# A change to a kernel

A Trainium2 kernel in Tile for eight cores. Each change is traced through the code before it is run; then its result is given, and at the end why.

## The inputs

From the reference program:

~~~python
kernel_name = 'mk_adaln_attn_ffn_d1_seqx_r8_ec3b6a'
~~~

The reference program's inputs, by name, type and shape, before any split over the cores:

~~~text
x: bfloat16 [8, 128, 256]
cond_2048: bfloat16 [8, 256]
L0_cond_coupling: bfloat16 [256, 256]
L0_cond_bias: bfloat16 [256]
L0_attn_qkv: bfloat16 [256, 768]
L0_attn_o_proj: bfloat16 [256, 256]
L0_attn_gamma: bfloat16 [256]
L0_attn_beta: bfloat16 [256]
L0_cond2_Wq: bfloat16 [16, 128, 8]
L0_cond2_Wk: bfloat16 [16, 128, 8]
L0_cond2_Wv: bfloat16 [16, 128, 8]
L0_cond2_Wo: bfloat16 [128, 128]
L0_ffn_w_gate_up: bfloat16 [2048, 256]
L0_ffn_w_down: bfloat16 [256, 1024]
~~~

## The kernel

This version passes the check below.

~~~python
import numpy as np
import ml_dtypes
import concourse.bass as bass
import concourse.tile as tile
from concourse import mybir
F32 = mybir.dt.float32
BF16 = mybir.dt.bfloat16
ALU = mybir.AluOpType
ACT = mybir.ActivationFunctionType
AX = mybir.AxisListType
T = 128
N = 256
H = 0.01
EPS = 0.08
AL = 0.7
BE = 0.8
KP = H * EPS
DQMAX = 0.1
GA = (-0.9753, -0.5039, -0.2423, -0.1527, -0.2281, -0.1057, -0.1073, -0.306)
GS = (-0.3691, -0.9016, -0.9312, -1.0478)
G0 = 0.7904
QMAX = 17.0
CC = H**3 / 3.0
def _tables():
    x = KP * BE
    R = 1 - x + x**2 / 2 - x**3 / 6 + x**4 / 24
    w0 = (1 - R) / x
    ps = AL / BE
    t = np.arange(T)
    Rt = R**t
    S = np.zeros((T, T))
    for tp in range(1, T):
        S[0, tp] = w0 * R ** (tp - 1) / 2
        for j in range(1, tp):
            S[j, tp] = w0 * (R ** (tp - 1 - j) + R ** (tp - j)) / 2
        S[tp, tp] = w0 / 2
    I = np.eye(T)
    L1 = -KP * H * S
    L2 = (1 - x / 2) * L1 - (KP * H / 2) * I
    L4 = (1 - x) * L1 - KP * H * I
    L = np.stack([L1, L2, L4 + L1, -L1], axis=1)
    def hl(v):
        hi = v.astype(ml_dtypes.bfloat16).astype(np.float64)
        return hi, v - hi
    rows = np.zeros((6, 3, T))
    rows[0] = 1.0
    rows[1] = -1.0
    for v, f in enumerate((0.0, 0.5, 1.0)):
        uq = 1 - (1 - f * x) * Rt
        uo = -ps * uq
        rows[2, v], rows[3, v] = hl(uq)
        rows[4, v], rows[5, v] = hl(uo)
    rows = rows[[1, 2, 3, 0, 4, 5]]
    return rows.astype(ml_dtypes.bfloat16), L.astype(ml_dtypes.bfloat16)
def input_shard_spec():
    core = ("core_a", "core_b", "hbm")
    return {"x": (core, None, None), "cond_2048": (core, None)}
def kernel(tc, ins, outs):
    nc = tc.nc
    out = outs[0]
    V, S, G, PE = nc.vector, nc.scalar, nc.gpsimd, nc.tensor
    const_cm = tc.sbuf_pool(name="const", bufs=1)
    const = const_cm.__enter__()
    psum_cm = tc.psum_pool(name="psum", bufs=1)
    psum = psum_cm.__enter__()
    cnt = [0]
    def bank(shape, dt=F32, tag="sv", bufs=None):
        bufs = {"sv": 4, "pr": 3, "dm": 1}[tag]
        cnt[0] += 1
        w = 512 if dt == F32 else 1024
        t = psum.tile([128, w], dt, name=f"{tag}{cnt[0]}", tag=tag, bufs=bufs)
        n = int(np.prod(shape[1:]))
        v = t[0 : shape[0], 0:n]
        if len(shape) == 3:
            v = v.rearrange("p (a b) -> p a b", a=shape[1])
        return v
    def sb(shape, dt, name):
        return const.tile(shape, dt, name=name)
    rows_np, L_np = _tables()
    rows_d = nc.inline_tensor(rows_np, name="rows_tab")
    L_d = nc.inline_tensor(L_np, name="drift_tab")
    order = tc.manual_schedule()
    order.__enter__()
    rows = sb([128, N], BF16, "rows")
    xs = sb([128, N], BF16, "xs")
    q0r = sb([1, N], BF16, "q0r")
    CT = sb([128, 2, N], BF16, "CT")
    rtab = sb([128, 3, T], BF16, "rtab")
    L = sb([128, 4, T], BF16, "L")
    gb = sb([2, N], BF16, "gb")
    WT = sb([128, 6, N], BF16, "WT")
    Wop = sb([128, 2, N], BF16, "Wop")
    w2 = sb([128, 3, 8], BF16, "w2")
    Wo2 = sb([128, 128], BF16, "Wo2")
    hB = sb([128, N], BF16, "hB")
    WguT = sb([128, 2, 2048], BF16, "WguT")
    WdT = sb([128, 8, N], BF16, "WdT")
    cond = ins["cond_2048"]
    ident = sb([128, 128], BF16, "ident")
    S.preload_act_table_set("exp_and_others")
    ones = sb([128, 128], BF16, "ones")
    V.memset(rows[:], 1.0)
    V.memset(ones[:], 1.0)
    nc.scalar.dma_start_transpose(out=CT[:], in_=ins["L0_cond_coupling"][:, :])
    nc.sync.dma_start(out=q0r[:], in_=cond[0:1, :])
    nc.sync.dma_start(out=xs[:], in_=ins["x"][0])
    nc.sync.dma_start(out=rows[0:3, :], in_=cond[0:1, :].broadcast_to([3, N]))
    G.dma_start(out=rows[3:4, :], in_=ins["L0_cond_bias"][:].rearrange("(o n) -> o n", o=1))
    G.memset(rtab[:], 0.0)
    nc.sync.dma_start(out=rtab[0:6], in_=rows_d[:, :, :])
    nc.sync.dma_start(out=L[:], in_=L_d[:, :, :])
    nc.sync.dma_start_transpose(out=WT[:], in_=ins["L0_attn_qkv"][:, :])
    nc.sync.dma_start(out=gb[0:1, :], in_=ins["L0_attn_gamma"][:].rearrange("(o n) -> o n", o=1))
    nc.sync.dma_start(out=gb[1:2, :], in_=ins["L0_attn_beta"][:].rearrange("(o n) -> o n", o=1))
    nc.sync.dma_start(out=Wop[:], in_=ins["L0_attn_o_proj"][:, :].rearrange("(a p) m -> p a m", p=128))
    nc.sync.dma_start(out=w2[:, 0, :], in_=ins["L0_cond2_Wq"][1])
    nc.sync.dma_start(out=w2[:, 1, :], in_=ins["L0_cond2_Wk"][1])
    nc.sync.dma_start(out=w2[:, 2, :], in_=ins["L0_cond2_Wv"][1])
    nc.sync.dma_start(out=Wo2[:], in_=ins["L0_cond2_Wo"][:, :])
    nc.sync.dma_start(out=hB[:], in_=cond[0:1, :].broadcast_to([128, N]))
    nc.sync.dma_start_transpose(out=WguT[:], in_=ins["L0_ffn_w_gate_up"][:, :])
    nc.sync.dma_start_transpose(out=WdT[:], in_=ins["L0_ffn_w_down"][:, :])
    G.memset(ident[:], 0.0)
    G.affine_select(out=ident[:], in_=ident[:], compare_op=ALU.not_equal, fill=1.0,
                    base=0, pattern=[[-1, 128]], channel_multiplier=1)
    identn = sb([128, 128], BF16, "identn")
    cmask = sb([128, 128], BF16, "cmask")
    ident3 = sb([128, 128], BF16, "ident3")
    Pc = sb([128, 2, N], BF16, "Pc")
    onesN = sb([128, 128], BF16, "onesN")
    grate = sb([128, T], F32, "grate")
    for i, v in enumerate(GA):
        V.memset(grate[:, i * 16 : i * 16 + 16], H * v)
    gtab = sb([128, T], BF16, "gtab")
    G.memset(gtab[:], 0.0)
    G.memset(gtab[0:4, :], 1.0)
    for i, v in enumerate(GS):
        G.memset(gtab[0:3, i * 32 : i * 32 + 32], v / 3.0)
    hbias = sb([128, 1], F32, "hbias")
    V.memset(hbias[:], H)
    g0bias = sb([128, 1], F32, "g0bias")
    V.memset(g0bias[:], H * G0)
    epsb = sb([128, 1], F32, "epsb")
    V.memset(epsb[:], 1e-5)
    V.memset(onesN[:], 1.0 / N)
    V.memset(Pc[:], -1.0 / N)
    Pc3 = sb([128, 2, N], BF16, "Pc3")
    V.memset(Pc3[:], -H / (3.0 * N))
    for t in (identn, cmask, ident3):
        V.memset(t[:], 0.0)
    def diagonal(t, v):
        G.affine_select(out=t, in_=t, compare_op=ALU.not_equal, fill=v, base=0, pattern=[[-1, 128]], channel_multiplier=1)
    dm = [bank([128, 512], tag="dm")]
    def warm(n):
        for _ in range(n):
            PE.matmul(dm[0][:, 0:128], ones[:], ones[:], start=True, stop=True)
    warm(16)
    vT = sb([128, 2], F32, "vT")
    pv = bank([128, 2], tag="pr")
    for a in range(2):
        PE.matmul(pv[:, a : a + 1], q0r[:, a * 128 : a * 128 + 128], ones[0:1, 0:1], start=True, stop=True)
    def x_mm(ps, a, start=True, stop=False):
        PE.matmul(ps, xs[:, a * 128 : a * 128 + 128], ident[:], start=start, stop=stop)
    def row_mm(ps, a, v, start=False):
        PE.matmul(ps, rows[:, a * 128 : a * 128 + 128], rtab[:, v - 2, :], start=start, stop=False)
    warm(5)
    Qs = [sb([128, 2, T + 1], F32, f"Qit{i}") for i in range(2)]
    z = sb([128, 2 * T + 2], F32, "z")
    s0 = sb([128, 2], F32, "s0")
    th0 = sb([128, 2], BF16, "th0")
    A0 = sb([128, 2, T], F32, "Ast")
    S.activation(th0[:], pv, ACT.Tanh)
    S.activation(s0[:], pv, ACT.Abs)
    S.mul(Qs[0][:, :, 0:1], pv.rearrange("p (a o) -> p a o", o=1), 1.0 / H)
    for a in range(2):
        S.activation(A0[:, a, :], grate[:], ACT.Exp, scale=s0[:, a : a + 1], bias=g0bias[:])
    V.tensor_copy(vT[:], pv)
    q0 = vT[:].rearrange("p (a o) -> p a o", o=1)
    for Qt in Qs[1:]:
        G.tensor_scalar(out=Qt[:, :, 0:1], in0=q0, scalar1=1.0 / H, scalar2=0.0, op0=ALU.mult, op1=ALU.add)
    diagonal(identn[:], -1.0)
    diagonal(ident3[:], H / 3.0)
    G.affine_select(out=cmask[:], in_=cmask[:], compare_op=ALU.is_ge, fill=-1e30, base=0, pattern=[[-1, 128]], channel_multiplier=1)
    ps0 = [bank([128, T]) for _ in range(2)]
    for a in range(2):
        for k in range(2):
            PE.matmul(ps0[a], CT[:, k, a * 128 : a * 128 + 128], th0[:, k : k + 1].broadcast_to([128, T]), start=(k == 0), stop=False)
        PE.matmul(ps0[a], rows[:, a * 128 : a * 128 + 128], gtab[:], start=False, stop=False)
        x_mm(ps0[a], a, start=False, stop=True)
    for a in range(2):
        V.tensor_tensor_scan(out=Qs[0][:, a, 1:], data0=A0[:, a, :], data1=ps0[a],
                             initial=Qs[0][:, a, 0:1], op0=ALU.mult, op1=ALU.add)
    vg = sb([128, 2, 2], F32, "vg")
    M = sb([128, 2, N], BF16, "M")
    VOw = sb([128, 2, N], BF16, "VOw")
    vgb = sb([128, 2], BF16, "vgb")
    bB = sb([128, 2, 128], BF16, "bB")
    u = sb([128, 2, 128], BF16, "u")
    wqk = sb([8, 2, 128], BF16, "wqk")
    Gqk = sb([128, 128], BF16, "Gqk")
    WvR = sb([128, 16, 8], BF16, "WvR")
    WvT = sb([128, 128], BF16, "WvT")
    Wvs = sb([128, 128], BF16, "Wvs")
    Bm = sb([128, N], F32, "Bm")
    def p_gb():
        pg_ = bank([128, 2, 2], tag="pr")
        for a in range(2):
            PE.matmul(pg_[:, a, :], gb[0:2, a * 128 : a * 128 + 128], ident[0:2, 0:2], start=True, stop=True)
        def fin():
            S.copy(vg[:], pg_)
            S.copy(vgb[:], pg_[:, :, 1])
        return fin
    def p_m():
        pm = bank([128, 2, N], tag="dm")
        for a in range(2):
            for k in range(2):
                PE.matmul(pm[:, a, :], WT[:, k, a * 128 : a * 128 + 128], WT[:, 2 + k, :], start=(k == 0), stop=(k == 1))
        return [lambda a=a: S.mul(M[:, a, :], pm[:, a, :], 1.0 / 16.0) for a in range(2)]
    pvo_ = []
    def p_vo(a):
        if a == 0:
            pvo_.append(bank([128, 2, N], tag="pr"))
        for k in range(2):
            PE.matmul(pvo_[0][:, a, :], WT[:, 4 + k, a * 128 : a * 128 + 128], Wop[:, k, :], start=(k == 0), stop=(k == 1))
        return lambda: S.copy(VOw[:], pvo_[0])
    def p_u():
        pu = bank([128, 2], tag="pr")
        for m in range(2):
            for a in range(2):
                PE.matmul(pu[:, m : m + 1], M[:, a, m * 128 : m * 128 + 128], vgb[:, a : a + 1], start=(a == 0), stop=(a == 1))
        return lambda: V.tensor_copy(u[:], pu.rearrange("p (m o) -> p m o", o=1).broadcast_to([128, 2, 128]))
    def p_wqk():
        pt = bank([8, 2, 128], BF16, tag="pr")
        for i in range(2):
            PE.transpose(pt[:, i, :], w2[:, i, :], ident[:])
        return lambda: S.copy(wqk[:], pt)
    def p_g():
        pt = bank([128, 128], tag="pr")
        PE.matmul(pt, wqk[:, 0, :], wqk[:, 1, :], start=True, stop=True)
        return lambda: S.mul(Gqk[:], pt, 1.0 / (8.0**0.5))
    def p_wv():
        pt = bank([128, 128], BF16, tag="pr")
        PE.transpose(pt, WvR[:].rearrange("p g d -> p (g d)"), ident[:])
        return lambda: S.copy(WvT[:], pt)
    def p_wvs():
        pt = bank([128, 128], tag="pr")
        PE.matmul(pt, WvT[:], Wo2[:], start=True, stop=True)
        return lambda: S.copy(Wvs[:], pt)
    def p_bm():
        G.tensor_scalar(out=Bm[:], in0=hB[:], scalar1=-1.0, scalar2=1e30, op0=ALU.add, op1=ALU.mult)
    qT = {}
    def cast_T(Q, i):
        qb = sb([128, 2, T], BF16, f"qb{i}")
        G.tensor_copy(qb[:], Q[:, :, 0:T])
        return qb
    def pe_T(qb, i):
        pq = bank([128, 2, T], BF16, tag="pr")
        for a in range(2):
            PE.transpose(pq[:, a, :], qb[:, a, :], ident[:])
        qt = sb([128, 2, T], BF16, f"qT{i}")
        qT[i] = qt
        return lambda: S.copy(qt[:], pq)
    def drift_mm(ps, drift):
        for a in range(2):
            for i, l in drift:
                PE.matmul(ps[a], qT[i][:, a, :], L[:, l, :], start=False, stop=False)
    def pre(v):
        ps = [bank([128, T]) for _ in range(2)]
        for a in range(2):
            x_mm(ps[a], a)
            row_mm(ps[a], a, v)
        return ps
    def close_mm(ps, th, w, idm, between=lambda: None):
        for a in range(2):
            for k in range(2):
                PE.matmul(ps[a], CT[:, k, a * 128 : a * 128 + 128], th[:, k, :], start=False, stop=False)
            PE.matmul(ps[a], idm[:], w[:, a, :], start=False, stop=True)
            if a == 0:
                between()
    ps = pre(2)
    warm(8)
    pending = []
    Q, Qn = Qs
    Qa = [Q[:, a, 0:T] for a in range(2)]
    sp = sb([128, 2, T], F32, "spc")
    th = sb([128, 2, T], BF16, "thc")
    w = sb([128, 2, T], BF16, "wc")
    A = sb([128, 2, T], F32, "A")
    E = sb([128, 2, T], F32, "E")
    qb = sb([128, 2, T], BF16, "qb2")
    qT[2] = sb([128, 2, T], BF16, "qT2")
    pq = [bank([128, T], BF16, tag="pr") for _ in range(2)]
    S.activation(sp[:, 0, :], Qa[0], ACT.Square, scale=CC**0.5)
    S.activation(th[:, 0, :], Qa[0], ACT.Tanh, scale=H)
    S.activation(sp[:, 1, :], Qa[1], ACT.Square, scale=CC**0.5)
    S.activation(th[:, 1, :], Qa[1], ACT.Tanh, scale=H)
    G.tensor_copy(qb[:, 0, :], Qa[0])
    V.tensor_copy(qb[:, 1, :], Qa[1])
    for a in range(2):
        G.tensor_scalar(out=E[:, a, :], in0=sp[:, a, :], scalar1=-1.5, scalar2=1.0 + H / 2, op0=ALU.mult, op1=ALU.add)
    for a in range(2):
        diagonal(Pc[:, a, a * 128 : a * 128 + 128], 1.0 - 1.0 / N)
        diagonal(Pc3[:, a, a * 128 : a * 128 + 128], H / 3.0 * (1.0 - 1.0 / N))
    PE.transpose(pq[0], qb[:, 0, :], ident[:])
    PE.matmul(ps[0], CT[:, 0, 0:128], th[:, 0, :], start=False, stop=False)
    PE.transpose(pq[1], qb[:, 1, :], ident[:])
    PE.matmul(ps[1], CT[:, 0, 128:256], th[:, 0, :], start=False, stop=False)
    V.scalar_tensor_tensor(out=w[:, 0, :], in0=sp[:, 0, :], scalar=2.0, in1=Qa[0], op0=ALU.mult, op1=ALU.mult)
    V.tensor_copy(qT[2][:, 0, :], pq[0])
    V.scalar_tensor_tensor(out=w[:, 1, :], in0=sp[:, 1, :], scalar=2.0, in1=Qa[1], op0=ALU.mult, op1=ALU.mult)
    PE.matmul(ps[0], ident[:], w[:, 0, :], start=False, stop=False)
    S.copy(qT[2][:, 1, :], pq[1])
    for a in range(2):
        S.activation(A[:, a, :], sp[:, a, :], ACT.Exp, scale=-3.0, bias=hbias[:])
    PE.matmul(ps[0], qT[2][:, 0, :], L[:, 0, :], start=False, stop=False)
    for a in range(2):
        PE.matmul(ps[a], CT[:, 1, a * 128 : a * 128 + 128], th[:, 1, :], start=False, stop=(a == 0))
    PE.matmul(ps[1], qT[2][:, 1, :], L[:, 0, :], start=False, stop=False)
    PE.matmul(ps[1], ident[:], w[:, 1, :], start=False, stop=True)
    nps = pre(2)
    b = sb([128, 2, T], F32, "b")
    for a in range(2):
        V.tensor_mul(b[:, a, :], ps[a], E[:, a, :])
    for a in range(2):
        V.tensor_tensor_scan(out=Qn[:, a, 1:], data0=A[:, a, :], data1=b[:, a, :], initial=Qn[:, a, 0:1],
                             op0=ALU.mult, op1=ALU.add)
    ps = nps
    warm(8)
    pending = []
    Q = Qs[1]
    Qc = [Q[:, a, 0:T] for a in range(2)]
    Q1 = [Q[:, a, 1:] for a in range(2)]
    XA = sb([128, 2, T], F32, "XA")
    XB = sb([128, 2, T], F32, "XB")
    XC = sb([128, 2, T], F32, "XC")
    XD = sb([128, 2, T], F32, "XD")
    hQ = sb([128, 2, T], BF16, "hQ")
    Ar = sb([128, 2, T], F32, "Ar")
    qb = cast_T(Q, 3)
    Q3x = sb([128, 2, T], F32, "Q3x")
    G.tensor_scalar(out=Q3x[:], in0=Q[:, :, 1:], scalar1=3.0, scalar2=0.0, op0=ALU.mult, op1=ALU.add)
    G.tensor_tensor(out=XA[:], in0=Q3x[:], in1=Q[:, :, 0:T], op=ALU.add)
    Qa = Qc
    for k in range(4):
        sp = sb([128, 2, T], F32, f"sr{k}")
        th = sb([128, 2, T], BF16, f"tr{k}")
        w = sb([128, 2, T], BF16, f"wr{k}")
        S.activation(sp[:, 0, :], Qa[0], ACT.Square, scale=CC**0.5)
        if k == 0:
            for a in range(2):
                S.activation(th[:, a, :], Qa[a], ACT.Tanh, scale=H)
        else:
            S.activation(th[:], Qx[:], ACT.Tanh, scale=H)
        V.scalar_tensor_tensor(out=sp[:, 1, :], in0=Qa[1], scalar=CC, in1=Qa[1], op0=ALU.mult, op1=ALU.mult)
        for a in range(2):
            V.scalar_tensor_tensor(out=w[:, a, :], in0=sp[:, a, :], scalar=-H, in1=Qa[a], op0=ALU.add, op1=ALU.mult)
        if k == 0:
            drift_mm(ps, [(2, 0)])
        if k == 0:
            close_mm(ps, th, w, identn, lambda: pending.insert(0, pe_T(qb, 3)))
            sr0 = sp
            nps = pre(3)
            for e in pending:
                e()
            drift_mm(nps, [(3, 1)])
            pm0, pm1 = p_m()
            pm0()
            pending = [pm1, p_gb()]
        else:
            close_mm(ps, th, w, identn)
        if k == 1:
            nps = pre(3)
            for e in pending:
                e()
            drift_mm(nps, [(3, 1)])
            S.activation(Ar[:, 0, :], sr0[:, 0, :], ACT.Exp, scale=-3.0, bias=hbias[:])
            p_vo(0)
            pending = [p_vo(1)]
        elif k == 2:
            nps = pre(4)
            for e in pending:
                e()
            drift_mm(nps, [(3, 2), (2, 3)])
            pu_evac = p_u()
            pending = []
            dm[0] = bank([128, 512], tag="dm")
        if k < 3:
            Qx = sb([128, 2, T], F32, f"Q{k + 2}")
            for a in range(2):
                V.scalar_tensor_tensor(out=Qx[:, a, :], in0=ps[a], scalar=0.5 if k < 2 else 1.0, in1=Qc[a], op0=ALU.mult, op1=ALU.add)
            if k == 0:
                Q2 = Qx
                G.tensor_tensor(out=XB[:], in0=Q2[:], in1=XA[:], op=ALU.subtract)
            elif k == 1:
                Q3 = Qx
                Q3y = sb([128, 2, T], F32, "Q3y")
                G.tensor_scalar(out=Q3y[:], in0=Q3[:], scalar1=2.0, scalar2=0.0, op0=ALU.mult, op1=ALU.add)
                G.tensor_tensor(out=XC[:], in0=Q3y[:], in1=XB[:], op=ALU.add)
            else:
                Q4 = Qx
            Qa = [Qx[:, a, :] for a in range(2)]
            ps = nps
    S.activation(Ar[:, 1, :], sr0[:, 1, :], ACT.Exp, scale=-3.0, bias=hbias[:])
    S.preload_act_table_set("natural_log_exp_and_others")
    for a in range(2):
        G.tensor_tensor(out=XD[:, a, :], in0=Q4[:, a, :], in1=XC[:, a, :], op=ALU.add)
    dl = sb([128, 2, T], BF16, "dl")
    r = sb([128, 2, T], F32, "r")
    for a in range(2):
        V.scalar_tensor_tensor(out=r[:, a, :], in0=ps[a], scalar=0.5, in1=XD[:, a, :], op0=ALU.mult, op1=ALU.add)
    for a in range(2):
        V.tensor_tensor_scan(out=dl[:, a, :], data0=Ar[:, a, :], data1=r[:, a, :], initial=0.0, op0=ALU.mult, op1=ALU.add)
    pu_evac()
    G.tensor_scalar(out=hQ[:], in0=Q[:, :, 1:], scalar1=H, scalar2=0.0, op0=ALU.mult, op1=ALU.add)
    G.tensor_copy(bB[:], vg[:, :, 1:2].broadcast_to([128, 2, 128]))
    G.tensor_copy(WvR[:], w2[:, 2:3, :].broadcast_to([128, 16, 8]))
    p_bm()
    cnt_ = sb([128, 1], F32, "cnt")
    okb = sb([128, 1], BF16, "okb")
    bad = sb([1, 1], mybir.dt.int32, "bad")
    zz = sb([128, 2, 2 * T], F32, "zz")
    zj = sb([128, 2 * T + 2], BF16, "zj")
    zc = sb([128, 2 * T], F32, "zc")
    G.tensor_scalar(out=zc[:], in0=hQ[:].rearrange("p a t -> p (a t)"), scalar1=1.0 / QMAX, scalar2=0.0, op0=ALU.mult, op1=ALU.add)
    G.tensor_tensor(out=zz[:, 1, :], in0=zc[:], in1=zc[:], op=ALU.mult)
    def zsq():
        S.activation(zz[:, 0, :], dl[:].rearrange("p a t -> p (a t)"), ACT.Square, scale=H / (3.0 * DQMAX))
        S.activation(z[:, 2 * T :].rearrange("p (a o) -> p a o", o=1), q0, ACT.Square, scale=1.0 / QMAX)
    def check_1():
        V.tensor_scalar(out=zj[:], in0=z[:], scalar1=1.0, scalar2=0.0, op0=ALU.is_le, op1=ALU.add, accum_out=cnt_[:])
    def check_2():
        V.tensor_scalar(out=okb[:], in0=cnt_[:], scalar1=float(2 * T + 2), scalar2=None, op0=ALU.not_equal)
    def check_3():
        pbad = bank([1, 1], tag="pr")
        PE.matmul(pbad, okb[:], ones[:, 0:1], start=True, stop=True)
        S.copy(bad[:], pbad)
    y = sb([128, N], BF16, "y")
    def post(terms, sfx):
        first = sfx == ""
        def sb_(shape, dt, name):
            return sb(shape, dt, name + sfx)
        x1 = sb_([128, N], F32, "x1")
        x1b = sb_([128, N], BF16, "x1b")
        Rm = sb_([128, N], F32, "Rm")
        c2 = sb_([128, 2, T], BF16, "c2")
        cg = sb_([128, 2, T], BF16, "cg")
        pcc = [bank([128, T]) for _ in range(2)]
        n = 2 * len(terms)
        for i, (cb, P, _) in enumerate(terms):
            if i and first:
                warm(8)
            for a in range(2):
                for m in range(2):
                    PE.matmul(pcc[m], P[:, a, m * 128 : m * 128 + 128], cb[:, a, :], start=(i + a == 0), stop=(2 * i + a == n - 1))
        S.activation(c2[:, 1, :], pcc[1], ACT.Square)
        V.tensor_scalar(out=cg[:, 0, :], in0=pcc[0], scalar1=vg[:, 0, 0:1], scalar2=None, op0=ALU.mult)
        S.activation(cg[:, 1, :], pcc[1], ACT.Copy, scale=vg[:, 1, 0:1])
        S.activation(c2[:, 0, :], pcc[0], ACT.Square)
        if first:
            zsq()
            warm(4)
        prs = bank([128, N], tag="pr")
        Y = sb_([128, 2, T], BF16, "Y")
        py = [bank([128, T]) for _ in range(2)]
        for a in range(2):
            for m in range(2):
                PE.matmul(py[m], M[:, a, m * 128 : m * 128 + 128], cg[:, a, :], start=(a == 0), stop=(a == 1))
        V.tensor_copy(Y[:, 0, :], py[0])
        pvr = bank([128, T + 1], tag="pr")
        for a in range(2):
            PE.matmul(pvr[:, 0:T], onesN[:], c2[:, a, :], start=(a == 0), stop=(a == 1))
        for a in range(2):
            PE.matmul(pvr[:, T : T + 1], c2[:, a, :], onesN[:, 0:1], start=(a == 0), stop=(a == 1))
        V.tensor_copy(Y[:, 1, :], py[1])
        pur = bank([128, T], tag="sv")
        for a in range(2):
            PE.matmul(pur, u[:, a, :], cg[:, a, :], start=(a == 0), stop=(a == 1))
        psc = bank([128, T])
        PE.matmul(psc, ident[:], cmask[:], start=True, stop=False)
        for a in range(2):
            PE.matmul(psc, Y[:, a, :], cg[:, a, :], start=False, stop=(a == 1))
        pvo = bank([128, N], tag="pr")
        for a in range(2):
            PE.matmul(pvo, cg[:, a, :], VOw[:, a, :], start=(a == 0), stop=(a == 1))
        PE.matmul(prs, ident[:], xs[:], start=True, stop=False)
        for a in range(2):
            PE.matmul(prs, bB[:, a, :], VOw[:, a, :], start=False, stop=False)
        for i, (cb, _, I) in enumerate(terms):
            for a in range(2):
                PE.matmul(prs[:, a * 128 : a * 128 + 128], cb[:, a, :], I[:], start=False, stop=(2 * i + a == n - 1))
        lnv = sb_([128, T + 1], F32, "lnv")
        rbc = sb_([128, T + 1], F32, "rbc")
        S.activation(lnv[:], pvr, ACT.Ln, bias=epsb[:])
        S.activation(rbc[:], lnv[:], ACT.Exp, scale=-0.5)
        rb, rc = rbc[:, 0:T], rbc[:, T : T + 1]
        R = sb_([128, N], F32, "R")
        VO = sb_([128, N], BF16, "VO")
        S.activation(VO[:], pvo, ACT.Copy, scale=rc)
        S1 = sb_([128, T], F32, "S1")
        Us = sb_([128, T], F32, "Us")
        Ub = sb_([128, T], F32, "Ub")
        V.tensor_copy(Us[:], pur)
        G.tensor_tensor(out=Ub[:], in0=Us[:], in1=rb, op=ALU.mult)
        if first:
            G.tensor_tensor(out=z[:, 0 : 2 * T], in0=zz[:, 0, :], in1=zz[:, 1, :], op=ALU.add)
        V.scalar_tensor_tensor(out=S1[:], in0=psc, scalar=rc, in1=rb, op0=ALU.mult, op1=ALU.mult)
        Sn = sb_([128, T], F32, "Sn")
        nm = sb_([128, 1], F32, "nm")
        V.tensor_tensor_reduce(out=Sn[:], in0=S1[:], in1=Ub[:], scale=-1.0, scalar=3e38, op0=ALU.add, op1=ALU.min, accum_out=nm[:])
        den = sb_([128, 1], F32, "den")
        ex = sb_([128, T], BF16, "ex")
        S.activation(ex[:], Sn[:], ACT.Exp, scale=-1.0, bias=nm[:])
        V.tensor_copy(R[:], prs)
        V.tensor_reduce(out=den[:], in_=ex[:], op=ALU.add, axis=AX.X)
        if first:
            e1, e2 = p_wqk(), p_wv()
        rden = sb_([128, 1], F32, "rden")
        pe_ = bank([128, T], BF16, tag="pr")
        if first:
            warm(5)
        PE.transpose(pe_, ex[:], ident[:])
        exT = sb_([128, T], BF16, "exT")
        V.tensor_copy(exT[:], pe_)
        V.reciprocal(rden[:], den[:])
        if first:
            check_1()
            e1()
            e2()
            e1, e2 = p_g(), p_wvs()
            e1()
            e2()
        po = bank([128, N])
        PE.matmul(po, exT[:], VO[:], start=True, stop=True)
        half = [slice(j * 128, j * 128 + 128) for j in range(2)]
        for c in half:
            V.scalar_tensor_tensor(out=x1b[:, c], in0=po[:, c], scalar=rden[:], in1=R[:, c], op0=ALU.mult, op1=ALU.add)
        if first:
            warm(4)
        hT = sb_([128, 2, 128], BF16, "hT")
        Z = sb_([128, 2, 128], BF16, "Z")
        xh = sb_([128, N], BF16, "xh")
        pz = [bank([128, 128]) for _ in range(2)]
        for j in range(2):
            PE.matmul(pz[j], Gqk[:], x1b[:, j * 128 : j * 128 + 128], start=True, stop=True)
        for c in half:
            V.tensor_mul(xh[:, c], x1b[:, c], hB[:, c])
        if first:
            check_2()
        S.copy(Z[:, 0, :], pz[0])
        V.tensor_copy(Z[:, 1, :], pz[1])
        xl = sb_([128, N], BF16, "xl")
        VW = sb_([128, 2, 128], BF16, "VW")
        pvw = bank([128, 2, 128], tag="pr")
        for k in range(2):
            PE.matmul(pvw[:, k, :], x1b[:, k * 128 : k * 128 + 128], Wvs[:], start=True, stop=True)
        S.copy(VW[:], pvw)
        S.activation(x1[:], po, ACT.Copy, scale=rden[:])
        G.tensor_tensor(out=Rm[:], in0=R[:], in1=x1b[:], op=ALU.subtract)
        G.tensor_tensor(out=xl[:], in0=x1[:], in1=Rm[:], op=ALU.add)
        sc, ats = [], []
        for j in range(2):
            pS = bank([128, N])
            PE.matmul(pS, Z[:, j, :], xh[:], start=True, stop=True)
            Sm = sb_([128, N], F32, f"Sm{j}")
            mj = sb_([128, 1], F32, f"mj{j}")
            V.tensor_tensor_reduce(out=Sm[:], in0=pS, in1=Bm[:], scale=-1.0, scalar=3e38, op0=ALU.add, op1=ALU.min, accum_out=mj[:])
            dj = sb_([128, 1], F32, f"dj{j}")
            at = sb_([128, N], BF16, f"at{j}")
            if j == 0:
                S.activation(at[:], Sm[:], ACT.Exp, scale=-1.0, bias=mj[:])
            else:
                S.activation(at[:], Sm[:], ACT.Exp, scale=-1.0, bias=mj[:], accum_out=dj[:])
            ats.append((at, dj))
        if first:
            check_3()
            S.preload_act_table_set("silu_and_others")
            warm(8)
        pd = [bank([128, 128], tag="sv") for _ in range(2)]
        for c in range(2):
            PE.matmul(pd[c], ident[:], x1b[:, c * 128 : c * 128 + 128], start=True, stop=False)
        hh = sb_([128, 8, 128], BF16, "hh")
        ss = [sb_([128, 1], F32, f"sc{j}") for j in range(2)]
        atT = [sb_([128, 2, 128], BF16, f"atT{j}") for j in range(2)]
        V.tensor_reduce(out=ats[0][1][:], in_=ats[0][0][:], op=ALU.add, axis=AX.X)
        phs = []
        for j in range(2):
            pat = bank([128, 2, 128], BF16, tag="pr")
            for k in range(2):
                PE.transpose(pat[:, k, :], ats[j][0][:, k * 128 : k * 128 + 128], ident[:])
            V.tensor_copy(atT[j][:], pat)
            if j == 0:
                for i in range(2):
                    V.reciprocal(ss[i][:], ats[i][1][:])
                for c in range(2):
                    PE.matmul(pd[c], ident[:], xl[:, c * 128 : c * 128 + 128], start=False, stop=False)
        for j in range(2):
            ph = bank([128, 128], tag="sv")
            for k in range(2):
                PE.matmul(ph, atT[j][:, k, :], VW[:, k, :], start=(k == 0), stop=(k == 1))
            V.tensor_scalar(out=hT[:, j, :], in0=ph, scalar1=ss[j][:], scalar2=vT[:, j : j + 1], op0=ALU.mult, op1=ALU.mult)
        pgu = {}
        def gu(g, j):
            if j == 0:
                pgu[g] = bank([128, 2, 128], tag=("sv", "pr", "pr", "pr", "dm", "sv", "sv", "pr")[len(pgu)])
            for i in range(2):
                o = (g * 2 + i) * 128
                PE.matmul(pgu[g][:, i, :], WguT[:, j, o : o + 128], hT[:, j, :], start=(j == 0 and i == 0), stop=(j == 1 and i == 1))
        for g in (0, 1, 4):
            gu(g, 0)
        for g in (0, 1, 4):
            gu(g, 1)
        for g in (2, 5, 3, 6, 7):
            gu(g, 0)
            gu(g, 1)
        sg = sb_([128, 8, 128], BF16, "sg")
        for g in range(4):
            S.activation(sg[:, 2 * g : 2 * g + 2, :], pgu[g], ACT.Silu)
        for g in range(4):
            for i in ((slice(2 * g, 2 * g + 2),) if g < 3 else (slice(6, 7), slice(7, 8))):
                V.tensor_mul(hh[:, i, :], sg[:, i, :], pgu[g + 4][:, i.start - 2 * g : i.stop - 2 * g, :])
        for i in range(8):
            for c in range(2):
                PE.matmul(pd[c], hh[:, i, :], WdT[:, i, c * 128 : c * 128 + 128], start=False, stop=(i == 7))
        S.copy(y[:, 0:128], pd[0])
        V.tensor_copy(y[:, 128:256], pd[1])
    def sequential():
        cs = sb([128, 2, T], BF16, "cs")
        DT = sb([128, 2, T], F32, "DTs")
        pbias = bank([128, 2])
        for a in range(2):
            PE.matmul(pbias[:, a : a + 1], rows[:, a * 128 : a * 128 + 128], ident[:, 3:4], start=True, stop=True)
        bs = sb([128, 2], F32, "bs")
        V.tensor_copy(bs[:], pbias)
        for a in range(2):
            ps = bank([128, T])
            PE.matmul(ps, xs[:, a * 128 : a * 128 + 128], ident[:], start=True, stop=True)
            V.tensor_scalar(out=DT[:, a, :], in0=ps, scalar1=bs[:, a : a + 1], scalar2=None, op0=ALU.add)
        q = sb([128, 2], F32, "q_s")
        p = sb([128, 2], F32, "p_s")
        V.tensor_copy(q[:], q0.rearrange("p a o -> p (a o)"))
        V.tensor_copy(p[:], q0.rearrange("p a o -> p (a o)"))
        v2 = lambda n, dt=F32: sb([128, 2], dt, n)
        th, t1, dq, dp, base, accq, accp, qn, pn = (
            [v2(f"th_s{i}", BF16) for i in range(4)], [v2(f"t1_s{i}") for i in range(4)],
            [v2(f"dq_s{i}") for i in range(4)], [v2(f"dp_s{i}") for i in range(4)],
            v2("base_s"), v2("accq_s"), v2("accp_s"), [v2(f"qn_s{i}") for i in range(3)], [v2(f"pn_s{i}") for i in range(3)])
        with tc.For_i(0, T) as i:
            V.tensor_copy(base[:], DT[:, :, bass.ds(i, 1)].rearrange("p a o -> p (a o)"))
            qs, pst = q, p
            for st in range(4):
                S.activation(th[st][:], qs[:], ACT.Tanh)
                pk = bank([128, 2])
                for a in range(2):
                    for k in range(2):
                        PE.matmul(pk[:, a : a + 1], CT[:, k, a * 128 : a * 128 + 128], th[st][:, k : k + 1],
                                  start=(k == 0), stop=(k == 1))
                t = t1[st]
                V.tensor_mul(t[:], qs[:], qs[:])
                V.tensor_scalar(out=t[:], in0=t[:], scalar1=-1.0 / 3.0, scalar2=1.0, op0=ALU.mult, op1=ALU.add)
                V.tensor_mul(t[:], t[:], qs[:])
                V.tensor_sub(t[:], t[:], pst[:])
                V.tensor_add(t[:], t[:], base[:])
                V.tensor_add(dq[st][:], t[:], pk)
                V.scalar_tensor_tensor(out=dp[st][:], in0=pst[:], scalar=-BE, in1=qs[:], op0=ALU.mult, op1=ALU.add)
                V.tensor_scalar(out=dp[st][:], in0=dp[st][:], scalar1=AL, scalar2=EPS, op0=ALU.add, op1=ALU.mult)
                w = 1.0 if st in (0, 3) else 2.0
                if st == 0:
                    V.tensor_copy(accq[:], dq[st][:])
                    V.tensor_copy(accp[:], dp[st][:])
                else:
                    V.scalar_tensor_tensor(out=accq[:], in0=dq[st][:], scalar=w, in1=accq[:], op0=ALU.mult, op1=ALU.add)
                    V.scalar_tensor_tensor(out=accp[:], in0=dp[st][:], scalar=w, in1=accp[:], op0=ALU.mult, op1=ALU.add)
                if st < 3:
                    c = H * 0.5 if st < 2 else H
                    V.scalar_tensor_tensor(out=qn[st][:], in0=dq[st][:], scalar=c, in1=q[:], op0=ALU.mult, op1=ALU.add)
                    V.scalar_tensor_tensor(out=pn[st][:], in0=dp[st][:], scalar=c, in1=p[:], op0=ALU.mult, op1=ALU.add)
                    qs, pst = qn[st], pn[st]
            for s_, a_ in ((q, accq), (p, accp)):
                V.scalar_tensor_tensor(out=s_[:], in0=a_[:], scalar=H / 6.0, in1=s_[:], op0=ALU.mult, op1=ALU.add)
                V.tensor_scalar(out=s_[:], in0=s_[:], scalar1=-20.0, scalar2=20.0, op0=ALU.max, op1=ALU.min)
            V.tensor_copy(cs[:, :, bass.ds(i, 1)].rearrange("p a o -> p (a o)"), q[:])
        return cs
    post([(hQ, Pc, ident), (dl, Pc3, ident3)], "")
    every = sb([128, 8, N], BF16, "every")
    gather = tc.collective(replica_groups=[list(range(8))], shared_outs=[every[:]], sems=4)
    cc = gather.__enter__()
    flag = nc.values_load(bad[:], min_val=0, max_val=128)
    with tc.If(flag != 0, preferred_fallthrough_block=False):
        post([(sequential(), Pc, ident)], "s")
    nc.sync.dma_start(out=out[0], in_=y[:])
    qs = [slice(h * 32, h * 32 + 32) for h in range(4)]
    inc = [cc.remote_dma_broadcast_einops(every[qs[h]], y[qs[h]], remote_sem=cc.sems[h], repeat="R p f -> S p R f") for h in range(4)]
    for h in range(4):
        cc.wait_inc(cc.sems[h], inc[h], acquire=[every[qs[h]]])
        (nc.scalar, nc.sync)[h % 2].dma_start(out=out[1:8, qs[h], :].rearrange("r p f -> p r f"), in_=every[qs[h], 1:8])
    gather.__exit__(None, None, None)
    order.__exit__(None, None, None)
    psum_cm.__exit__(None, None, None)
    const_cm.__exit__(None, None, None)
~~~

## The check

Each version is built for the chip and then run in the instruction-level simulator with its race detector on. The run must end, and the outputs must be finite and agree with the reference within bounds. A version can fail by a data race, a semaphore race, a deadlock, NaN or inf, wrong values, a read of memory that it has not written, or a refusal by the build. The simulator fills memory that was never written with NaN and refuses most reads of bytes that still belong to an earlier tile. Tile gives a tile its slot at its first write; tiles of one tag take their slots in the order in which the code first writes them, while other ready work may be reordered; a deadlock over slots is found when the kernel is built.

## Change 1, to the kernel above

~~~diff
--- before.py
+++ after.py
@@ -140,13 +140,17 @@
     V.memset(hbias[:], H)
     g0bias = sb([128, 1], F32, "g0bias")
     V.memset(g0bias[:], H * G0)
-    epsb = sb([128, 1], F32, "epsb")
-    V.memset(epsb[:], 1e-5)
+    epsb = sb([128, 2], F32, "epsb")
+    V.memset(epsb[:, 0:1], 1e-5 / (H * H))
+    V.memset(epsb[:, 1:2], 1e-5)
     V.memset(onesN[:], 1.0 / N)
     V.memset(Pc[:], -1.0 / N)
     Pc3 = sb([128, 2, N], BF16, "Pc3")
-    V.memset(Pc3[:], -H / (3.0 * N))
-    for t in (identn, cmask, ident3):
+    V.memset(Pc3[:], -1.0 / (3.0 * N))
+    ident2 = sb([128, 128], BF16, "ident2")
+    identh = [sb([128, 128], BF16, f"identh{i}") for i in range(2)]
+    hh_ = float(ml_dtypes.bfloat16(H))
+    for t in (identn, cmask, ident2, ident3, *identh):
         V.memset(t[:], 0.0)
     def diagonal(t, v):
         G.affine_select(out=t, in_=t, compare_op=ALU.not_equal, fill=v, base=0, pattern=[[-1, 128]], channel_multiplier=1)
@@ -164,7 +168,7 @@
     def row_mm(ps, a, v, start=False):
         PE.matmul(ps, rows[:, a * 128 : a * 128 + 128], rtab[:, v - 2, :], start=start, stop=False)
     warm(5)
-    Qs = [sb([128, 2, T + 1], F32, f"Qit{i}") for i in range(2)]
+    Qs = [sb([128, 2, T + 1], dt, f"Qit{i}") for i, dt in enumerate((F32, BF16))]
     z = sb([128, 2 * T + 2], F32, "z")
     s0 = sb([128, 2], F32, "s0")
     th0 = sb([128, 2], BF16, "th0")
@@ -179,7 +183,7 @@
     for Qt in Qs[1:]:
         G.tensor_scalar(out=Qt[:, :, 0:1], in0=q0, scalar1=1.0 / H, scalar2=0.0, op0=ALU.mult, op1=ALU.add)
     diagonal(identn[:], -1.0)
-    diagonal(ident3[:], H / 3.0)
+    diagonal(ident2[:], 2.0)
     G.affine_select(out=cmask[:], in_=cmask[:], compare_op=ALU.is_ge, fill=-1e30, base=0, pattern=[[-1, 128]], channel_multiplier=1)
     ps0 = [bank([128, T]) for _ in range(2)]
     for a in range(2):
@@ -249,14 +253,10 @@
     def p_bm():
         G.tensor_scalar(out=Bm[:], in0=hB[:], scalar1=-1.0, scalar2=1e30, op0=ALU.add, op1=ALU.mult)
     qT = {}
-    def cast_T(Q, i):
-        qb = sb([128, 2, T], BF16, f"qb{i}")
-        G.tensor_copy(qb[:], Q[:, :, 0:T])
-        return qb
     def pe_T(qb, i):
         pq = bank([128, 2, T], BF16, tag="pr")
         for a in range(2):
-            PE.transpose(pq[:, a, :], qb[:, a, :], ident[:])
+            PE.transpose(pq[:, a, :], qb[:, a, 0:T], ident[:])
         qt = sb([128, 2, T], BF16, f"qT{i}")
         qT[i] = qt
         return lambda: S.copy(qt[:], pq)
@@ -270,13 +270,6 @@
             x_mm(ps[a], a)
             row_mm(ps[a], a, v)
         return ps
-    def close_mm(ps, th, w, idm, between=lambda: None):
-        for a in range(2):
-            for k in range(2):
-                PE.matmul(ps[a], CT[:, k, a * 128 : a * 128 + 128], th[:, k, :], start=False, stop=False)
-            PE.matmul(ps[a], idm[:], w[:, a, :], start=False, stop=True)
-            if a == 0:
-                between()
     ps = pre(2)
     warm(8)
     pending = []
@@ -300,7 +293,12 @@
         G.tensor_scalar(out=E[:, a, :], in0=sp[:, a, :], scalar1=-1.5, scalar2=1.0 + H / 2, op0=ALU.mult, op1=ALU.add)
     for a in range(2):
         diagonal(Pc[:, a, a * 128 : a * 128 + 128], 1.0 - 1.0 / N)
-        diagonal(Pc3[:, a, a * 128 : a * 128 + 128], H / 3.0 * (1.0 - 1.0 / N))
+        diagonal(Pc3[:, a, a * 128 : a * 128 + 128], (1.0 - 1.0 / N) / 3.0)
+    dl0 = sb([128, 2, 1], F32, "dl0")
+    dl1 = sb([128, 2, 1], F32, "dl1")
+    G.tensor_scalar(out=dl1[:], in0=Qn[:, :, 0:1], scalar1=-3.0, scalar2=0.0, op0=ALU.mult, op1=ALU.add)
+    G.tensor_scalar(out=dl0[:], in0=Q[:, :, 0:1], scalar1=3.0, scalar2=0.0, op0=ALU.mult, op1=ALU.add)
+    G.tensor_tensor(out=dl0[:], in0=dl0[:], in1=dl1[:], op=ALU.add)
     PE.transpose(pq[0], qb[:, 0, :], ident[:])
     PE.matmul(ps[0], CT[:, 0, 0:128], th[:, 0, :], start=False, stop=False)
     PE.transpose(pq[1], qb[:, 1, :], ident[:])
@@ -322,96 +320,96 @@
     for a in range(2):
         V.tensor_mul(b[:, a, :], ps[a], E[:, a, :])
     for a in range(2):
-        V.tensor_tensor_scan(out=Qn[:, a, 1:], data0=A[:, a, :], data1=b[:, a, :], initial=Qn[:, a, 0:1],
+        V.tensor_tensor_scan(out=Qn[:, a, 1:], data0=A[:, a, :], data1=b[:, a, :], initial=Q[:, a, 0:1],
                              op0=ALU.mult, op1=ALU.add)
     ps = nps
-    warm(8)
-    pending = []
+    nps = pre(3)
+    drift_mm(ps, [(2, 0)])
+    pm0, pm1 = p_m()
     Q = Qs[1]
     Qc = [Q[:, a, 0:T] for a in range(2)]
-    Q1 = [Q[:, a, 1:] for a in range(2)]
     XA = sb([128, 2, T], F32, "XA")
     XB = sb([128, 2, T], F32, "XB")
     XC = sb([128, 2, T], F32, "XC")
     XD = sb([128, 2, T], F32, "XD")
-    hQ = sb([128, 2, T], BF16, "hQ")
     Ar = sb([128, 2, T], F32, "Ar")
-    qb = cast_T(Q, 3)
     Q3x = sb([128, 2, T], F32, "Q3x")
     G.tensor_scalar(out=Q3x[:], in0=Q[:, :, 1:], scalar1=3.0, scalar2=0.0, op0=ALU.mult, op1=ALU.add)
-    G.tensor_tensor(out=XA[:], in0=Q3x[:], in1=Q[:, :, 0:T], op=ALU.add)
-    Qa = Qc
-    for k in range(4):
-        sp = sb([128, 2, T], F32, f"sr{k}")
-        th = sb([128, 2, T], BF16, f"tr{k}")
-        w = sb([128, 2, T], BF16, f"wr{k}")
-        S.activation(sp[:, 0, :], Qa[0], ACT.Square, scale=CC**0.5)
-        if k == 0:
-            for a in range(2):
-                S.activation(th[:, a, :], Qa[a], ACT.Tanh, scale=H)
-        else:
-            S.activation(th[:], Qx[:], ACT.Tanh, scale=H)
-        V.scalar_tensor_tensor(out=sp[:, 1, :], in0=Qa[1], scalar=CC, in1=Qa[1], op0=ALU.mult, op1=ALU.mult)
-        for a in range(2):
-            V.scalar_tensor_tensor(out=w[:, a, :], in0=sp[:, a, :], scalar=-H, in1=Qa[a], op0=ALU.add, op1=ALU.mult)
-        if k == 0:
-            drift_mm(ps, [(2, 0)])
-        if k == 0:
-            close_mm(ps, th, w, identn, lambda: pending.insert(0, pe_T(qb, 3)))
-            sr0 = sp
+    G.tensor_tensor(out=XA[:], in0=Q3x[:], in1=Qn[:, :, 0:T], op=ALU.add)
+    diagonal(identh[0][:], hh_)
+    diagonal(identh[1][:], H - hh_)
+    diagonal(ident3[:], H / 3.0)
+    def stage_tiles(k):
+        return (sb([128, 2, T], F32, f"sr{k}"), sb([128, 2, T], BF16, f"tr{k}"), sb([128, 2, T], BF16, f"wr{k}"))
+    def add_Q(ps, idm):
+        for a in range(2):
+            PE.matmul(ps[a], idm[:], Qc[a], start=False, stop=False)
+    def close_mm(ps, th, w):
+        def c_mm(a, k):
+            PE.matmul(ps[a], CT[:, k, a * 128 : a * 128 + 128], th[:, k, :], start=False, stop=(a == 0 and k == 1))
+        c_mm(0, 0)
+        c_mm(1, 0)
+        PE.matmul(ps[0], identn[:], w[:, 0, :], start=False, stop=False)
+        c_mm(0, 1)
+        c_mm(1, 1)
+        PE.matmul(ps[1], identn[:], w[:, 1, :], start=False, stop=True)
+    sr0, th, w = stage_tiles(0)
+    warm(4)
+    pT = pe_T(Q, 3)
+    add_Q(ps, ident2)
+    add_Q(nps, ident2)
+    S.activation(sr0[:, 0, :], Qc[0], ACT.Square, scale=CC**0.5)
+    for a in range(2):
+        S.activation(th[:, a, :], Qc[a], ACT.Tanh, scale=H)
+    V.scalar_tensor_tensor(out=w[:, 0, :], in0=sr0[:, 0, :], scalar=-H, in1=Qc[0], op0=ALU.add, op1=ALU.mult)
+    V.scalar_tensor_tensor(out=sr0[:, 1, :], in0=Qc[1], scalar=CC, in1=Qc[1], op0=ALU.mult, op1=ALU.mult)
+    V.scalar_tensor_tensor(out=w[:, 1, :], in0=sr0[:, 1, :], scalar=-H, in1=Qc[1], op0=ALU.add, op1=ALU.mult)
+    close_mm(ps, th, w)
+    pT()
+    pm0()
+    gb_evac = p_gb()
+    p_vo(0)
+    vo_evac = p_vo(1)
+    drift_mm(nps, [(3, 1)])
+    for k in range(1, 4):
+        P, ps = ps, nps
+        f = 0.5 if k < 3 else 1.0
+        sp, th, w = stage_tiles(k)
+        for a in range(2):
+            S.activation(sp[:, a, :], P[a], ACT.Square, scale=(CC * f**3) ** 0.5)
+            S.activation(th[:, a, :], P[a], ACT.Tanh, scale=H * f)
+        for a in range(2):
+            V.scalar_tensor_tensor(out=w[:, a, :], in0=sp[:, a, :], scalar=-H * f, in1=P[a], op0=ALU.add, op1=ALU.mult)
+        close_mm(ps, th, w)
+        for a in range(2):
+            if k == 1:
+                V.scalar_tensor_tensor(out=XB[:, a, :], in0=P[a], scalar=0.5, in1=XA[:, a, :], op0=ALU.mult, op1=ALU.subtract)
+            elif k == 2:
+                V.tensor_add(XC[:, a, :], P[a], XB[:, a, :])
+            else:
+                V.tensor_add(XD[:, a, :], P[a], XC[:, a, :])
+        if k == 1:
+            pm1()
+            gb_evac()
             nps = pre(3)
-            for e in pending:
-                e()
+            add_Q(nps, ident)
             drift_mm(nps, [(3, 1)])
-            pm0, pm1 = p_m()
-            pm0()
-            pending = [pm1, p_gb()]
-        else:
-            close_mm(ps, th, w, identn)
-        if k == 1:
-            nps = pre(3)
-            for e in pending:
-                e()
-            drift_mm(nps, [(3, 1)])
-            S.activation(Ar[:, 0, :], sr0[:, 0, :], ACT.Exp, scale=-3.0, bias=hbias[:])
-            p_vo(0)
-            pending = [p_vo(1)]
         elif k == 2:
+            vo_evac()
             nps = pre(4)
-            for e in pending:
-                e()
             drift_mm(nps, [(3, 2), (2, 3)])
             pu_evac = p_u()
-            pending = []
             dm[0] = bank([128, 512], tag="dm")
-        if k < 3:
-            Qx = sb([128, 2, T], F32, f"Q{k + 2}")
-            for a in range(2):
-                V.scalar_tensor_tensor(out=Qx[:, a, :], in0=ps[a], scalar=0.5 if k < 2 else 1.0, in1=Qc[a], op0=ALU.mult, op1=ALU.add)
-            if k == 0:
-                Q2 = Qx
-                G.tensor_tensor(out=XB[:], in0=Q2[:], in1=XA[:], op=ALU.subtract)
-            elif k == 1:
-                Q3 = Qx
-                Q3y = sb([128, 2, T], F32, "Q3y")
-                G.tensor_scalar(out=Q3y[:], in0=Q3[:], scalar1=2.0, scalar2=0.0, op0=ALU.mult, op1=ALU.add)
-                G.tensor_tensor(out=XC[:], in0=Q3y[:], in1=XB[:], op=ALU.add)
-            else:
-                Q4 = Qx
-            Qa = [Qx[:, a, :] for a in range(2)]
-            ps = nps
-    S.activation(Ar[:, 1, :], sr0[:, 1, :], ACT.Exp, scale=-3.0, bias=hbias[:])
+    for a in range(2):
+        S.activation(Ar[:, a, :], sr0[:, a, :], ACT.Exp, scale=-3.0, bias=hbias[:])
     S.preload_act_table_set("natural_log_exp_and_others")
-    for a in range(2):
-        G.tensor_tensor(out=XD[:, a, :], in0=Q4[:, a, :], in1=XC[:, a, :], op=ALU.add)
     dl = sb([128, 2, T], BF16, "dl")
     r = sb([128, 2, T], F32, "r")
     for a in range(2):
         V.scalar_tensor_tensor(out=r[:, a, :], in0=ps[a], scalar=0.5, in1=XD[:, a, :], op0=ALU.mult, op1=ALU.add)
     for a in range(2):
-        V.tensor_tensor_scan(out=dl[:, a, :], data0=Ar[:, a, :], data1=r[:, a, :], initial=0.0, op0=ALU.mult, op1=ALU.add)
+        V.tensor_tensor_scan(out=dl[:, a, :], data0=Ar[:, a, :], data1=r[:, a, :], initial=dl0[:, a, :], op0=ALU.mult, op1=ALU.add)
     pu_evac()
-    G.tensor_scalar(out=hQ[:], in0=Q[:, :, 1:], scalar1=H, scalar2=0.0, op0=ALU.mult, op1=ALU.add)
     G.tensor_copy(bB[:], vg[:, :, 1:2].broadcast_to([128, 2, 128]))
     G.tensor_copy(WvR[:], w2[:, 2:3, :].broadcast_to([128, 16, 8]))
     p_bm()
@@ -420,9 +418,9 @@
     bad = sb([1, 1], mybir.dt.int32, "bad")
     zz = sb([128, 2, 2 * T], F32, "zz")
     zj = sb([128, 2 * T + 2], BF16, "zj")
-    zc = sb([128, 2 * T], F32, "zc")
-    G.tensor_scalar(out=zc[:], in0=hQ[:].rearrange("p a t -> p (a t)"), scalar1=1.0 / QMAX, scalar2=0.0, op0=ALU.mult, op1=ALU.add)
-    G.tensor_tensor(out=zz[:, 1, :], in0=zc[:], in1=zc[:], op=ALU.mult)
+    zc = sb([128, 2, T], F32, "zc")
+    G.tensor_scalar(out=zc[:], in0=Q[:, :, 1:], scalar1=H / QMAX, scalar2=0.0, op0=ALU.mult, op1=ALU.add)
+    G.tensor_tensor(out=zz[:, 1, :], in0=zc[:].rearrange("p a t -> p (a t)"), in1=zc[:].rearrange("p a t -> p (a t)"), op=ALU.mult)
     def zsq():
         S.activation(zz[:, 0, :], dl[:].rearrange("p a t -> p (a t)"), ACT.Square, scale=H / (3.0 * DQMAX))
         S.activation(z[:, 2 * T :].rearrange("p (a o) -> p a o", o=1), q0, ACT.Square, scale=1.0 / QMAX)
@@ -487,10 +485,12 @@
             PE.matmul(prs, bB[:, a, :], VOw[:, a, :], start=False, stop=False)
         for i, (cb, _, I) in enumerate(terms):
             for a in range(2):
-                PE.matmul(prs[:, a * 128 : a * 128 + 128], cb[:, a, :], I[:], start=False, stop=(2 * i + a == n - 1))
+                for j, idm in enumerate(I):
+                    PE.matmul(prs[:, a * 128 : a * 128 + 128], cb[:, a, :], idm[:], start=False,
+                              stop=(2 * i + a == n - 1 and j == len(I) - 1))
         lnv = sb_([128, T + 1], F32, "lnv")
         rbc = sb_([128, T + 1], F32, "rbc")
-        S.activation(lnv[:], pvr, ACT.Ln, bias=epsb[:])
+        S.activation(lnv[:], pvr, ACT.Ln, bias=epsb[:, 0:1] if first else epsb[:, 1:2])
         S.activation(rbc[:], lnv[:], ACT.Exp, scale=-0.5)
         rb, rc = rbc[:, 0:T], rbc[:, T : T + 1]
         R = sb_([128, N], F32, "R")
@@ -680,13 +680,13 @@
                 V.tensor_scalar(out=s_[:], in0=s_[:], scalar1=-20.0, scalar2=20.0, op0=ALU.max, op1=ALU.min)
             V.tensor_copy(cs[:, :, bass.ds(i, 1)].rearrange("p a o -> p (a o)"), q[:])
         return cs
-    post([(hQ, Pc, ident), (dl, Pc3, ident3)], "")
+    post([(Q[:, :, 1:], Pc, identh), (dl, Pc3, [ident3])], "")
     every = sb([128, 8, N], BF16, "every")
     gather = tc.collective(replica_groups=[list(range(8))], shared_outs=[every[:]], sems=4)
     cc = gather.__enter__()
     flag = nc.values_load(bad[:], min_val=0, max_val=128)
     with tc.If(flag != 0, preferred_fallthrough_block=False):
-        post([(sequential(), Pc, ident)], "s")
+        post([(sequential(), Pc, [ident])], "s")
     nc.sync.dma_start(out=out[0], in_=y[:])
     qs = [slice(h * 32, h * 32 + 32) for h in range(4)]
     inc = [cc.remote_dma_broadcast_einops(every[qs[h]], y[qs[h]], remote_sem=cc.sems[h], repeat="R p f -> S p R f") for h in range(4)]
~~~

### Trace

**Step 1. The diff, in order.**
- `epsb` becomes two columns, and `Pc3` loses its factor H. New constants are `ident2` and `identh[0..1]`.
- `Qs[1]` becomes BF16, and `ident2` takes the early diagonal.
- `cast_T` and the old `close_mm` go. `pe_T` slices `0:T`.
- `dl0` and `dl1` are added.
- The Qn scan takes `initial=Q[:, a, 0:1]`.
- `warm(8)` is removed. `pre(3)`, `drift_mm` and `p_m()` move ahead of the refinement, and `warm(4)` is added.
- The four-stage loop is rewritten: the stages read PSUM as `P[a]`, with Q added by matmul (tag sv; p_gb, p_vo and pe_T on pr; p_m on dm).
- The last scan starts from `dl0`. `hQ` goes and `zc` is 3-D.
- In `post`, `I` becomes a list and the eps column depends on `first`.

**Step 2. Constants.** Does every new matrix get its bytes before use? `for t in (identn, cmask, ident2, ident3, *identh)` zeroes them. `diagonal(ident2[:], 2.0)` stands before the first `add_Q`, and `diagonal(identh[..])` and `diagonal(ident3[:], H / 3.0)` stand before `post`. Both `epsb` columns are set. Closed.

**Step 3. The BF16 Q.** Who writes column 0 of `Qs[1]`? The loop `for Qt in Qs[1:]` does. The scan writes columns 1 to 128, so each row of 129 is full. `cb[:, a, :]` of `Q[:, :, 1:]` starts at an odd element, two bytes past its row start. The Trainium skill's SBUF page requires only a multiple of the element size, so the operand is legal. The PE transpose writes BF16 runs of 128 from even starts, so every pair is an aligned word.

The scan starts at the F32 `Q[:, a, 0:1]`, while column 0 holds the rounded value. `dl0` = 3·Q_f32 − 3·Q_bf16 makes up the difference, because dl/3 is added to Q.

**Step 4. Stage algebra.** The old Q2 was 0.5·ps + Q. The new ps carries `ident2`, so 0.5·P = Q + 0.5·increment.
- For k=1, f=0.5: `sp` = CC·f³·P² = f·CC·Q2², and `w` = (sp − H·f)·P = (CC·Q2² − H)·Q2, as before.
- For k=2, P comes from the early `pre(3)`, which also got `ident2`. f is 0.5 again.
- For k=3, P got `add_Q(nps, ident)` once and f=1.
- XB = 0.5P − XA, XC = 2·Q3 + XB and XD = Q4 + XC, equal to the old terms.
- Drifts are (2,0), (3,1), (3,1) and (3,2)+(2,3), unchanged.

The values hold on paper.

**Step 5. Scaling in `post`.** The terms are now q/H. Variance grows by 1/H² and eps with it, so `rbc` carries H and each product with `rb` or `rc` cancels. The residual uses `identh` = bf16(H) plus the remainder, and `ident3` = H/3 for dl. `sequential()` returns q, with `epsb[:, 1:2]` and `[ident]`. The stop flag falls on the last `idm`. Consistent.

**Step 6. PSUM operands.** Does any Vector instruction take two PSUM tensors? In `w`, in0 is `sp` (SBUF) and in1 is P. XB, XC and XD each take one P. One PSUM input each, as the PSUM page requires.

**Step 7. Tag sv, four slots.** ps0 takes 2, pre(2) takes 2, and the second pre(2) reuses ps0 after its scans. `pre(3)` reuses the first pair after `V.tensor_mul(b...)`. At k=1, `pre(3)` needs P's pair, whose last reader, XB, stands above it. At k=2, `pre(4)` needs the pair last read by XC, also above. No cycle.

**Step 8. Tag pr, three slots.** pv, pq[0] and pq[1] come first. pe_T takes pv's slot, p_gb takes pq[0]'s after `V.tensor_copy(qT[2]...)`, and p_vo takes pq[1]'s after `S.copy`. p_u takes pe_T's slot, and `pT()` has been issued well before. The evacuations `gb_evac` (k=1) and `vo_evac` (k=2) precede later uses, and M and vgb are complete before `p_u`. Closed.

**Step 9. Tag dm, one slot.** `bufs = {"sv": 4, "pr": 3, "dm": 1}[tag]`. The first tile is `dm = [bank([128, 512], tag="dm")]`, written by every `warm` through `dm[0]`. `p_m` makes another: `pm = bank([128, 2, N], tag="dm")`, and does not change `dm[0]`. The list is re-pointed only at k == 2 by `dm[0] = bank([128, 512], tag="dm")`.

Formerly warm(16), warm(5), warm(8) and warm(8) all came before `p_m()`, and no warm came between it and the re-pointing. Is that still so? The new order is `pm0, pm1 = p_m()`, then the XA work, `sr0, th, w = stage_tiles(0)`, then `warm(4)`. That warm writes `dm[0][:, 0:128]`, which is still the first tile.

So the first tile's accessors now include four matmuls that stand after pm's first write. A tile's release depends on all its accessors. pm's first matmul needs the only dm slot, which needs that release, which needs `warm(4)`. Both are TensorE instructions under `tc.manual_schedule()`, and `warm(4)` stands behind `p_m`'s matmuls. Each waits for the other.

**Step 10. Can the order escape it?** Could the four matmuls be placed ahead of pm's? They have no data dependence on pm, so a free scheduler could lift them. The manual schedule, however, is opened before all this code and closed only at the end. How it treats a blocked engine is not printed.

The passing code has a slot wait on later-written work, in `gu(6, 0)`, which needs `pgu[0]` freed by a Silu written below it. That Silu is on another engine, so each engine's written order suffices there. Here both sides share one engine, so written order gives a cycle. TensorE's reorder window pulls only LDWEIGHTS ahead; its MATMULs stay in order, so the hardware gives no way out.

**Step 11. Weighing.** Arithmetic, operands, sv and pr all close. The one fault is the dm slot: old tile, pm, then the old tile again in a single buffer. It is met while the kernel is built, before any value is computed. The forecast is a deadlock over the dm slot; the remaining doubt is whether the scheduler may lift `warm(4)` over the blocked `p_m`.

Verdict before the run: it deadlocks (chance of passing: 14 in 100).

### Result

The version deadlocked.

~~~text
concourse.bass_interp.DeadlockException: Deadlock detected!
Tile dm13_340 (needed by I-341, InstMatmult from kernel.py::221) is waiting for a slot of tag 'dm' of pool 'psum' (bufs=1); all of that tag's slots are held by dm1_185.
If the tiles on a line above must be live at the same time, raise bufs= for their tag or give some of them another tag.
Core 0, ins I-342, InstMatmult from kernel.py::221 deadlocked waiting for instruction I-341, InstMatmult from kernel.py::221 to start in instruction I-342
Core 0, ins I-343, InstMatmult from kernel.py::221 deadlocked waiting for instruction I-342, InstMatmult from kernel.py::221 to start in instruction I-343
Core 0, ins I-365, InstMatmult from kernel.py::160 deadlocked waiting for instruction I-344, InstMatmult from kernel.py::221 to start in instruction I-365
Core 0, ins I-366, InstMatmult from kernel.py::160 deadlocked waiting for instruction I-365, InstMatmult from kernel.py::160 to start in instruction I-366
Core 0, ins I-367, InstMatmult from kernel.py::160 deadlocked waiting for instruction I-366, InstMatmult from kernel.py::160 to start in instruction I-367
Core 0, ins I-370, InstMatmult from kernel.py::259 deadlocked waiting for instruction I-368, InstMatmult from kernel.py::160 to start in instruction I-370
Core 0, ins I-371, InstMatmult from kernel.py::259 deadlocked waiting for instruction I-370, InstMatmult from kernels/tile_own_3
~~~

## Trying a fix

Step 9 found this fault. The message's dm13_340 is the `pm` tile, needed by the first `p_m` matmul I-341 (line 221); dm1_185, the holder, is `dm[0]`. I-365 to I-368 (line 160) are `warm(4)`, queued behind I-344. The message is cut at I-371.

~~~diff
--- before.py
+++ after.py
@@ -326,4 +326,5 @@
     nps = pre(3)
     drift_mm(ps, [(2, 0)])
+    warm(4)
     pm0, pm1 = p_m()
     Q = Qs[1]
@@ -355,5 +356,4 @@
         PE.matmul(ps[1], identn[:], w[:, 1, :], start=False, stop=True)
     sr0, th, w = stage_tiles(0)
-    warm(4)
     pT = pe_T(Q, 3)
     add_Q(ps, ident2)
~~~

All matmuls into the first dm tile now stand before `p_m`, so its release waits for nothing behind I-341. The next warm follows the re-pointing at k == 2, whose slot is freed by `pm0` and `pm1`, both issued earlier. The four warm matmuls stay, with no new tile. Tags sv and pr close as traced. The remaining risk is a hidden value fault from the BF16 Q or the 1/H scaling, which this build never reached. Chance of passing: 86 in 100.

The patched version passed the check.

The run confirms that the build orders the instructions and that the outputs agree with the reference, so no second fault in the BF16 Q or the 1/H scaling showed; the patched version was not run on a chip. The patch cures the fault for the check. It gives up only the place of the four `warm(4)` matmuls: they now precede `p_m`'s matmuls instead of standing directly before `pe_T`'s transposes.

## Why change 1 failed

In Tile a tile's release depends on all its accessors, including those written after another tile of the same tag has asked for the slot. With one slot and both tiles written by one engine in its written order, such a late access on that same engine closes a cycle. Before the change, the last early `warm(8)` stood before `p_m()`, and the next tile for `warm` was made at k == 2.

On a chip. The build stops while the instructions are being ordered, so no program exists and nothing reaches a chip.

The trace in hindsight. The forecast was right, and by the true cause. Step 9 decided it.

Step 10 left open whether the scheduler would lift `warm(4)` over the blocked matmuls; the message settles that it did not. The patched version passed, which bears out steps 7 and 8 on the other tags as far as the build tests them.

To carry over. When a change moves a tile's first write in a tag whose slots are all held, list every use of the tile whose slot it needs, including those through a saved handle such as `dm[0]`. Check that none has to wait for the new tile's first write, either by standing behind it on the same engine in a kept written order or through a wait on another engine.
